# A change to a kernel

A Trainium2 kernel in raw Bass. Each change is traced through the code before it is run; then its result is given, and at the end why.

## The inputs

The reference program's inputs, by name, type and shape:

~~~text
x: float32 [16, 64, 128]
ctx_1024: float32 [16, 1601, 128]
mask_BxS2_bk0: bool [16, 1601]
L0_xattn_Wq: float32 [128, 1024]
L0_xattn_Wkv: float32 [128, 2048]
L0_xattn_Wo: float32 [1024, 128]
L0_xattn_ln1_w: float32 [128]
L0_xattn_ln1_b: float32 [128]
L0_xattn_ln2_w: float32 [128]
L0_xattn_ln2_b: float32 [128]
L0_attn_norm_w: float32 [128]
L0_attn_norm_b: float32 [128]
L0_attn_W_in: float32 [128, 256]
L0_attn_W_gate: float32 [128, 256]
L0_attn_W_dt: float32 [256, 256]
L0_attn_b_dt: float32 [256]
L0_attn_W_B: float32 [256, 16]
L0_attn_W_C: float32 [256, 16]
L0_attn_A_log: float32 [256, 16]
L0_attn_W_out: float32 [256, 128]
L0_ffn_g1: float32 [128]
L0_ffn_g2: float32 [128]
L0_ffn_Wq: float32 [128, 128]
L0_ffn_Wkc: float32 [32, 128]
L0_ffn_Wvc: float32 [32, 128]
L0_ffn_Wo: float32 [128, 128]
L0_ffn_Wr: float32 [8, 128]
L0_ffn_expert_bias: float32 [8]
L0_ffn_sW1: float32 [128, 128]
L0_ffn_sW2: float32 [128, 128]
L0_ffn_sW3: float32 [128, 128]
L0_ffn_eW1: float32 [8, 128, 128]
L0_ffn_eW2: float32 [8, 128, 128]
L0_ffn_eW3: float32 [8, 128, 128]
L1_xattn_g1: float32 [128]
L1_xattn_b1: float32 [128]
L1_xattn_g2: float32 [128]
L1_xattn_b2: float32 [128]
L1_xattn_Wq: float32 [128, 1024]
L1_xattn_Wkv: float32 [128, 2048]
L1_xattn_Wout: float32 [1024, 128]
L1_attn_in_proj_w: float32 [512, 128]
L1_attn_conv_w: float32 [256, 1, 4]
L1_attn_conv_b: float32 [256]
L1_attn_A_log: float32 [4]
L1_attn_dt_w: float32 [4, 256]
L1_attn_dt_b: float32 [4]
L1_attn_B_w: float32 [256, 256]
L1_attn_C_w: float32 [256, 256]
L1_attn_D: float32 [4]
L1_attn_ln_w: float32 [256]
L1_attn_ln_b: float32 [256]
L1_attn_out_proj_w: float32 [128, 256]
L1_ffn_w_gate: float32 [352, 128]
L1_ffn_w_up: float32 [352, 128]
L1_ffn_w_down: float32 [128, 352]
~~~

## The kernel

This version passes the check below. Parts that the changes do not touch are left out, as marked.

~~~python
from contextlib import ExitStack
import numpy as np
import concourse.bass as bass
from concourse import mybir
F32 = mybir.dt.float32
F16 = mybir.dt.float16
BF16 = mybir.dt.bfloat16
U8 = mybir.dt.uint8
U32 = mybir.dt.uint32
I32 = mybir.dt.int32
ALU = mybir.AluOpType
ACT = mybir.ActivationFunctionType
AX = mybir.AxisListType
P = 128
B, L, D = 16, 64, 128
TOK = B * L
NT = TOK // P
PAIRS = B // 2
S = 1601
# ... lines 20 to 24 left out
HL = H * L
# ... lines 26 to 29 left out
FT = -(-FI // P)
# ... lines 31 to 38 left out
    def __init__(self, eng, sem, base=0):
        self.eng, self.sem, self.base, self.n = eng, sem, base, 0
# ... lines 41 to 79 left out
def constants(nc, glob, name):
    ident, fold = glob["ident"], glob["fold"]
    made = glob["sem"](f"{name}_made")
    with nc.Block() as block:
        @block.gpsimd
        def _(pool):
            pool.memset(ident[:, :], 0.0).then_inc(made, 1)
            pool.wait_ge(made, 1)
            pool.affine_select(out=ident[:, :], in_=ident[:, :], compare_op=ALU.not_equal, fill=1.0, base=0,
                               pattern=[[-1, P]], channel_multiplier=1).then_inc(made, 1)
            pool.wait_ge(made, 2)
            pool.affine_select(out=fold[:, :], in_=ident[:, :], compare_op=ALU.not_equal, fill=-1.0, base=-(P - 1),
                               pattern=[[0, P]], channel_multiplier=1).then_inc(made, 1)
            pool.wait_ge(made, 3)
def cross_attention(nc, glob, name, ctx_dram, mask_dram, w_dram):
    masked = mask_dram is not None
    ident, fold, xres = glob["ident"], glob["fold"], glob["xres"]
    with ExitStack() as st:
        def sb(n, shape, dt=F32):
            return st.enter_context(nc.sbuf_tensor(f"{name}_{n}", shape, dt))
        def sem(n):
            return glob["sem"](f"{name}_{n}")
        psum = st.enter_context(nc.psum_tensor(f"{name}_psum", [P, 8, 512], F32))
# ... lines 103 to 107 left out
        vec = sb("vec", [P, 4])
# ... lines 109 to 160 left out
        def halves(pool, n):
# ... lines 162 to 166 left out
            pool.tensor_tensor(x16[:, 1, :, :], xt[:, :, :], x16[:, 0, :, :], ALU.subtract).then_inc(x16_ready, 1)
# ... lines 168 to 229 left out
        with ExitStack() as pre:
            def tmp(n, shape, dt=F32):
                return pre.enter_context(nc.sbuf_tensor(f"{name}_{n}", shape, dt))
# ... lines 233 to 268 left out
            with nc.Block() as block:
                @block.sync
                def _(sp):
                    q, kv, o = w_dram["Wq"], w_dram["Wkv"], w_dram["Wo"]
                    for k, n in enumerate(("w1", "b1", "w2", "b2")):
                        sp.dma_start(vec[:, k:k + 1], w_dram[n].rearrange("(d o) -> d o", o=1)).then_inc(vec_in, 16)
# ... lines 275 to 332 left out
                def _(act):
                    for n in range(N_PREP):
                        if n in by_act:
                            act.wait_ge(prep_ready, n + 1)
                            out, src = copy_of(n, by_act[n])
                            act.activation(out, src, ACT.Copy).then_inc(prep_act, 1)
                        elif n == LATX:
                            act.wait_ge(prep_ready, n + 1)
                            act.activation(latT_hi[:, :], slot_of(n), ACT.Copy).then_inc(latT_hi_ready, 1)
                        elif n in halved:
                            act.wait_ge(prep_ready, n + 1)
                            k = halved[n] - 1
                            act.activation(heads_of(qk_hi[k // 2], 8 * (k % 2)), by_heads(n), ACT.Copy).then_inc(qk_hi_ready, 1)
                            if k == 1:
                                act.wait_ge(lnT_ready, 1)
                                act.activation(lnT_hi[:, :], lnT[:, :], ACT.Copy).then_inc(lnT_hi_ready, 1)
                @block.gpsimd
                def _(pool):
# ... lines 351 to 364 left out
                    pool.tensor_tensor(lat_lo[:, 0, :, :], latx[:, :, :], lat_hi[:, 0, :, :], ALU.subtract).then_inc(lat16_ready, 1)
                @block.vector
                def _(v):
# ... lines 368 to 400 left out
                    v.tensor_tensor(latT_lo[:, :], slot_of(LATX), latT_hi[:, :], ALU.subtract).then_inc(latT_lo_ready, 1)
                    for n in halved:
                        k = halved[n] - 1
                        v.wait_ge(qk_hi_ready, k + 1)
                        v.tensor_tensor(heads_of(qk_lo[k // 2], 8 * (k % 2)), by_heads(n), heads_of(qk_hi[k // 2], 8 * (k % 2)),
                                        ALU.subtract).then_inc(qk_lo_ready, 1)
                        if k == 1:
                            v.wait_ge(lnT_hi_ready, 1)
                            v.tensor_tensor(lnT_lo[:, :], lnT[:, :], lnT_hi[:, :], ALU.subtract).then_inc(prep_done, 1)
# ... lines 410 to 412 left out
        attention_loop(nc, glob, name, st, sb, sem, psum, locals(), mask_dram, context_stats, context_normal)
# ... lines 414 to 418 left out
def attention_loop(nc, glob, name, st, sb, sem, psum, held, mask_dram, context_stats, context_normal):
    ident, xres = glob["ident"], glob["xres"]
# ... lines 421 to 424 left out
    NC_ = HL // P
# ... lines 426 to 531 left out
        def ready(self, item, bank=1):
            return 2 * (base_items(self.i, self.par, self.first, 0) + self.index[item]) + 1 + bank
        def free(self, item, bank=1):
# ... lines 535 to 540 left out
        def ready(self, item, bank=1):
# ... lines 542 to 564 left out
    def queries_part(a, bank, aux, q, k):
        src = aux[:, 512 * bank:512 * bank + 512].rearrange("p (c h k l) -> p c h k l", h=2, k=2, l=L)[:, :, :, k, :]
        c = (a % 2) * (NC_ // 2) + bank * (NC_ // 4)
        if k == 0:
            dst = q[a // 2][0][:, c:c + NC_ // 4, :].rearrange("p c (h l) -> p c h l", l=L)
        else:
            dst = q[:, (a // 2) * HL + c * P:(a // 2) * HL + (c + NC_ // 4) * P].rearrange("p (c h l) -> p c h l", h=2, l=L)
# ... lines 572 to 586 left out
    with nc.Block() as block:
# ... lines 588 to 800 left out
        def _(act):
            def parts(at, item):
# ... lines 803 to 809 left out
                for bank in range(2):
# ... lines 811 to 813 left out
                    high, src = queries_part(a, bank, at.place(item), q_hi, 0)
                    act.activation(high, src, ACT.Copy, scale=Q_UNIT).then_inc(hi_ready, 1)
            def probabilities(u, at):
# ... lines 817 to 824 left out
                act.activation(p_hi[r][rows, :], score[r][rows, :], ACT.Exp, scale=SCORE_UNIT, **bias).then_inc(p_hi_ready, 1)
                act.activation(score[r][rows, :], score[r][rows, :], ACT.Exp, scale=SCORE_UNIT, **bias).then_inc(p32_ready, 1)
# ... lines 827 to 830 left out
            def body(at):
# ... lines 832 to 838 left out
                act.activation(sum_c[:, 0:8, at.par, :], acc[0].rearrange("p (h l) -> p h l", l=L), ACT.Copy).then_inc(sum_out, 1)
            every(act, before, body)
        @block.gpsimd
        def _(pool):
            def low(whole, lo, hi):
                return pool.tensor_tensor(lo, whole, hi, ALU.subtract)
            def later_high(at):
# ... lines 846 to 848 left out
                for half in range(2):
                    for s in range(2):
                        dst, src = later_part(s, q_hi, half)
                        pool.tensor_copy(dst, src).then_inc(hi_ready, 2)
# ... lines 853 to 939 left out
        def _(v):
# ... lines 941 to 949 left out
            def consume(at, item):
                kind, a = item
                aux = at.place(item)
                if kind == "q":
                    for bank in range(2):
                        v.wait_ge(hi_ready, at.n * HI_PARTS + 2 * a + bank + 1)
                        (hi, src), (lo, _) = (queries_part(a, bank, aux, q, 0) for q in (q_hi, q_lo))
                        v.scalar_tensor_tensor(lo, src, Q_UNIT, hi, ALU.mult, ALU.subtract).then_inc(aux_free, 1)
# ... lines 958 to 981 left out
                elif kind == "turn":
# ... lines 983 to 987 left out
                    v.tensor_tensor(shift_rows[:, :, 0, :], shift[:, :, :], turned, ALU.subtract)
                    v.tensor_tensor(shift[:, :, :], shift[:, :, :], turned, ALU.subtract).then_inc(aux_free, 2)
                    v.wait_ge(aux_free, at.free(item))
                    v.tensor_tensor(shift_rows[:, :, 1, :], shift[:, :, :], shift_rows[:, :, 0, :], ALU.subtract).then_inc(shift_ready, 1)
# ... lines 992 to 1019 left out
            def body(at):
                for u in range(STEPS):
                    j, r = u // 2, u % RING
                    rows = slice(0, TAIL if j == CT else P)
                    v.wait_ge(p32_ready, at.half + u + 1)
                    v.tensor_tensor(p_lo[r][rows, :], score[r][rows, :], p_hi[r][rows, :], ALU.subtract).then_inc(p_lo_ready, 1)
# ... lines 1026 to 1058 left out
def selective_scan(nc, glob, w):
    name, ident, xres = "ssm", glob["ident"], glob["xres"]
    DI, N = 256, 16
# ... lines 1062 to 1064 left out
    CW = TOK // HALVES
    with ExitStack() as st:
        def sb(n, shape, dt=F32):
            return st.enter_context(nc.sbuf_tensor(f"{name}_{n}", shape, dt))
        def sem(n):
            return glob["sem"](f"{name}_{n}")
        psum = st.enter_context(nc.psum_tensor(f"{name}_psum", [P, 8, 512], F32))
        slot = [psum[:, 2 * k:2 * k + 2, :].rearrange("p a b -> p (a b)") for k in range(4)]
        vec, b_dt = sb("vec", [P, 2]), sb("b_dt", [P, KH])
# ... lines 1074 to 1080 left out
        xnT = sb("xnT", [P, TOK])
        gate, dt, dtz = ([sb(f"{n}{k}", [P, TOK]) for k in range(KH)] for n in ("gate", "dt", "dtz"))
        pick, bc = sb("pick", [2 * N, N, P]), sb("bc", [2 * N, TOK])
        bc_dram = glob["bc_dram"]
        c_row = [sb(f"c_row{q}", [P, TOK]) for q in range(2)]
        state = [[sb(f"state{q}{k}", [P, TOK]) for k in range(KH)] for q in range(2)]
        read = [[sb(f"read{q}{k}", [P, TOK]) for k in range(KH)] for q in range(2)]
        drive = [sb(f"drive{k}", [P, TOK]) for k in range(KH)]
        b_wide, drive_p = sb("b_wide", [P, TOK]), sb("drive_p", [P, TOK])
# ... lines 1090 to 1102 left out
        decay = [psum[:, 6 + c, :] for c in range(HALVES)]
        def half(c):
            return slice(c * CW, (c + 1) * CW)
# ... lines 1106 to 1118 left out
        with nc.Block() as block:
            @block.sync
            def _(sp):
# ... lines 1122 to 1126 left out
                for k, n in enumerate(("norm_w", "norm_b")):
                    sp.dma_start(vec[:, k:k + 1], w[n].rearrange("(d o) -> d o", o=1)).then_inc(vec_in, 16)
# ... lines 1129 to 1134 left out
                for s in range(N):
                    if s > 1:
                        sp.wait_ge(read_ready, (s - 1) * KH)
                    if s % 2 == 0 and s + 2 < N:
                        if s:
                            sp.wait_ge(drive_p_ready, s // 2)
                        sp.dma_start(b_wide[:, :], bc_dram[s + 2:s + 3, :].to_broadcast([P, TOK])).then_inc(b_in, 16)
                    sp.dma_start(c_row[s % 2][:, :], bc_dram[N + s:N + s + 1, :].to_broadcast([P, TOK])).then_inc(c_in[s % 2], 16)
# ... lines 1143 to 1160 left out
            def _(pe):
                def product(dst, parts, made):
                    for c in range(HALVES):
                        for n, (a, b) in enumerate(parts):
                            ins = pe.matmul(dst[:, half(c)], a, b[:, half(c)], start=n == 0, stop=n == len(parts) - 1)
                    ins.then_inc(made, 1)
# ... lines 1167 to 1184 left out
                for k in range(KH):
                    product(slot[1 + k], [(W_fold[:, k * P:(k + 1) * P], xnT)], dt_made)
                product(slot[3][0:2 * N, :], [(W_fold[:, DI:WIDE], xnT)], bc_made)
                for k in range(KH):
                    if k == 1:
                        pe.wait_ge(dt_exp, 1)
                    product(slot[k], [(W_in[:, k * P:(k + 1) * P], xnT)], z_made)
                def rows(o):
# ... lines 1193 to 1198 left out
                    product(b_row, [(pick[:, o.s, :], bc)], b_ready)
# ... lines 1200 to 1207 left out
                for k in range(KH):
                    pe.wait_ge(dtz_ready, k + 1)
                    product(slot[k], [(W_gate[:, k * P:(k + 1) * P], xnT)], gate_made)
# ... lines 1211 to 1226 left out
            def _(act):
                act.activation(pick[:, :, :], ident[0:2 * N, 0:N].unsqueeze(2).to_broadcast([2 * N, N, P]), ACT.Copy).then_inc(pick_ready, 1)
                act.wait_ge(in_turned, 1)
                act.activation(W_inT[:, :], slot[2][:, 0:DI], ACT.Copy).then_inc(inT_ready, 1)
# ... lines 1231 to 1233 left out
                act.activation(W_fold[:, :], slot[3][:, 0:WIDE], ACT.Copy).then_inc(fold_ready, 1)
                act.wait_ge(vec_in, 48)
                act.wait_ge(turned, 1)
                act.activation(xnT[:, :], slot[0], ACT.Identity, scale=vec[:, 0:1], bias=vec[:, 1:2]).then_inc(xnT_ready, 1)
# ... lines 1238 to 1241 left out
                act.activation(bc[:, :], slot[3][0:2 * N, :], ACT.Copy).then_inc(bc_ready, 1)
# ... lines 1243 to 1247 left out
                def body(o):
                    for k in range(KH):
                        if o.first:
                            act.wait_ge(dt_ready, k + 1)
                        for c in range(HALVES):
                            if not (o.first and k == 0):
                                act.wait_ge(state_ready, o.states(k, c - 1))
                            act.activation(decay[c], dt[k][:, half(c)], ACT.Exp, scale=A[:, k, o.s:o.s + 1]).then_inc(decay_ready, 1)
                    if o.first:
                        for k in range(KH):
                            act.wait_ge(gate_made, k + 1)
                            act.activation(gate[k][:, :], slot[k], ACT.Copy).then_inc(gate_copied, 1)
# ... lines 1260 to 1264 left out
            def _(v):
# ... lines 1266 to 1268 left out
                for x, r in ((xn, r2), (u, r1)):
                    for t in range(NT):
                        ins = v.tensor_scalar(x[:, t, :], xres[:, t, :], mv[:, t, 0:1], r[:, t:t + 1], ALU.subtract, ALU.mult)
# ... lines 1272 to 1314 left out
def expert_block(nc, glob, w):
    name, ident, xres = "moe", glob["ident"], glob["xres"]
    NE, TOP, NH, DK = 8, 2, 4, 32
    Q, K4, VR, O, UP, GATED, DOWN = 0, 1, 2, 3, 4, 4 + 1 + NE, 4 + 2 * (1 + NE)
    NW = 4 + 3 * (1 + NE)
    GT = 4
    GROUPS = NT // GT
    WR = DK + NE
    WT_ITEMS = [range(0, UP)] + [range(k, min(k + 8, NW)) for k in range(UP, NW, 8)]
    with ExitStack() as st:
        def sb(n, shape, dt=F32):
            return st.enter_context(nc.sbuf_tensor(f"{name}_{n}", shape, dt))
        def sem(n):
            return glob["sem"](f"{name}_{n}")
# ... lines 1329 to 1334 stand in the diff
        r1, r2 = roots[:, 0, :], roots[:, 1, :]
        u, nx, xf = sb("u", [P, NT, D]), sb("nx", [P, NT, D]), sb("xf", [P, NT, D])
        nxT, qT, k4T, xfT = (sb(n, [P, TOK]) for n in ("nxT", "qT", "k4T", "xfT"))
        vals = sb("vals", [P, NT, 2, DK])
        mxs, sums = ([sb(f"{n}{g}", [P, GT, NH]) for g in range(GROUPS)] for n in ("mxs", "sums"))
        less, probs = ([sb(f"{n}{g}", [P, GT, NH, L]) for g in range(GROUPS)] for n in ("less", "probs"))
        probsT = [sb(f"probsT{g}", [P, GT, NH // 2, P]) for g in range(GROUPS)]
        heads_outT = [sb(f"heads_outT{g}", [P, GT * P]) for g in range(GROUPS)]
        lg, rw = sb("lg", [P, NT, NE]), sb("rw", [P, NT, NE])
        col = [sb(f"col{k}", [P, NT]) for k in range(4)]
        best, place = sb("best", [P, NT, 8]), sb("place", [P, NT, 8], U32)
        placef, eq = sb("placef", [P, NT, TOP]), [sb(f"eq{k}", [P, NT, NE]) for k in range(TOP)]
# ... lines 1347 to 1353 stand in the diff
            sem(n) for n in ("q_made", "k_made", "v_made", "q_ready", "k_ready", "v_ready", "s_made", "less_ready", "exp_ready", "probs_ready",
                             "pT_made", "pT_ready", "ho_made", "ho_ready", "o_made", "x1_ready"))
        pT_ready_v = sem("pT_ready_v")
        (xf_ready, xf_turned, xfT_ready, lg_made, lg_read, rw_less, rw_exp, top_less, top_exp, comb_ready) = (
# ... lines 1358 to 1363 stand in the diff
            @block.sync
            def _(sp):
                sp.dma_start(W[:, Q, :], w["Wq"]).then_inc(heads_in, 16)
                for h in range(NH):
                    sp.dma_start(W[DK * h:DK * h + DK, K4, :], w["Wkc"]).then_inc(heads_in, 16)
                sp.dma_start(W[0:DK, VR, :], w["Wvc"]).then_inc(heads_in, 16)
                sp.dma_start(W[DK:WR, VR, :], w["Wr"]).then_inc(heads_in, 16)
                sp.dma_start(W[:, O, :], w["Wo"]).then_inc(heads_in, 16)
                for k, n in enumerate(("g1", "g2")):
                    sp.dma_start(vec[:, k:k + 1], w[n].rearrange("(d o) -> d o", o=1)).then_inc(heads_in, 16)
                for at, s, e, loaded in ((UP, "sW1", "eW1", up_in), (GATED, "sW3", "eW3", gated_in), (DOWN, "sW2", "eW2", down_in)):
                    sp.dma_start(W[:, at, :], w[s]).then_inc(loaded, 16)
                    sp.dma_start(W[:, at + 1:at + 1 + NE, :], w[e].rearrange("e f d -> f e d")).then_inc(loaded, 16)
                sp.dma_start(bias_r[:, :], w["expert_bias"].rearrange("(o e) -> o e", o=1).to_broadcast([P, NE])).then_inc(bias_in, 16)
            HEADS_IN = 16 * (2 + 1 + NH + 3)
# ... lines 1379 to 1386 stand in the diff
                    for c in range(2):
                        cols = slice(c * 512, c * 512 + 512)
                        ins = pe.matmul(dst[:, cols], lhs, rhs[:, cols], start=True, stop=True)
                    ins.then_inc(made, 1)
                def weights(n, dst):
                    for k, j in enumerate(WT_ITEMS[n]):
                        rows = WR if j == VR else P
                        ins = pe.transpose(dst[:, k * P:k * P + rows], W[0:rows, j, :], ident[0:rows, 0:rows])
# ... lines 1395 to 1403 left out
                pe.wait_ge(wt_ready, 1)
                pe.wait_ge(nxT_ready, 1)
                product(slot[2], WT[:, Q, :], nxT, q_made)
                product(slot[3], WT[:, K4, :], nxT, k_made)
# ... lines 1408 to 1410 left out
                for t in range(NT):
                    for b in range(2):
                        own = slice(t * P + L * b, t * P + L * b + L)
                        for h in range(NH):
                            r = slice(DK * h, DK * h + DK)
                            ins = pe.matmul(psum[L * b:L * b + L, h, t * L:(t + 1) * L], qT[r, own], k4T[r, own], start=True, stop=True)
                ins.then_inc(s_made, 1)
                for t in range(NT):
                    for b in range(2):
                        for r in (slice(0, L), slice(L, P)):
                            ins = pe.matmul(slot[2][r, (2 * t + b) * DK:(2 * t + b + 1) * DK], nxT[:, t * P + L * b:t * P + L * b + L], WT[:, VR, 0:DK],
                                            start=True, stop=True)
                ins.then_inc(v_made, 1)
                for n in range(1, len(WT_ITEMS)):
# ... lines 1425 to 1427 left out
                    if n > 2:
                        pe.wait_ge(wt_ready, n - 1)
# ... lines 1430 to 1437 left out
                def values(g):
                    pe.wait_ge(wt_ready, len(WT_ITEMS))
                    pe.wait_ge((pT_ready, pT_ready_v)[g], 1)
                    for t in range(GT):
                        for b in range(2):
                            for h in range(NH):
                                r = slice(L * (h % 2), L * (h % 2) + L)
                                ins = pe.matmul(psum[DK * h:DK * h + DK, 4 + g, t * P + L * b:t * P + L * b + L], vals[r, g * GT + t, b, :],
                                                probsT[g][r, t, h // 2, L * b:L * b + L], start=True, stop=True)
                    ins.then_inc(ho_made, 1)
                def project(g):
                    pe.wait_ge(ho_ready, g + 1)
                    for t in range(GT):
                        ins = pe.matmul(psum[:, 6 + g, t * P:(t + 1) * P], heads_outT[g][:, t * P:(t + 1) * P], WT[:, O, :], start=True, stop=True)
                    ins.then_inc(o_made, 1)
                turn(0)
                values(0)
                turn(1)
                project(0)
                values(1)
                project(1)
# ... lines 1459 to 1491 stand in the diff
                    items = WT_ITEMS[n]
                    act.wait_ge(wt_made, n + 1)
                    if n == 0:
                        act.activation(WT[:, 0:VR, :].rearrange("p j d -> p (j d)"), src[:, 0:VR * P], ACT.Copy)
                        act.activation(WT[:, VR, 0:WR], src[:, VR * P:VR * P + WR], ACT.Copy)
                        act.activation(WT[:, O, :], src[:, O * P:(O + 1) * P], ACT.Copy).then_inc(wt_ready, 1)
                    else:
                        act.activation(WT[:, items[0]:items[-1] + 1, :].rearrange("p j d -> p (j d)"), src[:, 0:len(items) * P], ACT.Copy).then_inc(wt_ready, 1)
                def exps(g):
                    act.wait_ge(less_ready, g + 1)
                    act.activation(less[g][:, :, :, :], less[g][:, :, :, :], ACT.Exp, scale=float(1.0 / np.sqrt(np.float32(DK)))).then_inc(exp_ready, 1)
                weights(0, slot[0])
                act.wait_ge(turned, 1)
                act.activation(nxT[:, :], slot[1], ACT.Copy, scale=vec[:, 0:1]).then_inc(nxT_ready, 1)
                act.wait_ge(q_made, 1)
                act.activation(qT[:, :], slot[2], ACT.Copy).then_inc(q_ready, 1)
                act.wait_ge(v_made, 1)
                act.activation(vals[:, :, :, :].rearrange("p t b d -> p (t b d)"), slot[2][:, 0:2 * NT * DK], ACT.Copy).then_inc(v_ready, 1)
# ... lines 1510 to 1512 left out
                for n in range(2, len(WT_ITEMS)):
                    weights(n, slot[2 + n % 2])
                act.wait_ge(pT_made, 1)
                act.activation(probsT[0][:, :, :, :].rearrange("p t k c -> p (t k c)"), slot[0], ACT.Copy).then_inc(pT_ready, 1)
                for g in range(GROUPS):
# ... lines 1518 to 1524 stand in the diff
                        act.activation(rw[:, :, :], lg[:, :, :], ACT.Exp).then_inc(rw_exp, 1)
                        act.wait_ge(top_less, 1)
                        act.activation(col[1][:, :], col[0][:, :], ACT.Exp).then_inc(top_exp, 1)
                    act.wait_ge(up_made, e + 1)
# ... lines 1529 to 1534 stand in the diff
                normal_stats(v, steps, xres, stats, mv)
                twice_normal(v, steps, mv, roots, rt, rv, RMS_EPS)
                for t in range(NT):
                    ins = v.tensor_scalar(nx[:, t, :], xres[:, t, :], mv[:, t, 0:1], r2[:, t:t + 1], ALU.subtract, ALU.mult)
                ins.then_inc(norm_ready, 1)
                for t in range(NT):
                    steps.mark(v.tensor_scalar(u[:, t, :], xres[:, t, :], mv[:, t, 0:1], r1[:, t:t + 1], ALU.subtract, ALU.mult))
# ... lines 1542 to 1545 left out
                for g in range(GROUPS):
                    steps.link(v.tensor_reduce(mxs[g][:, :, :], scores(g), AX.X, ALU.max))
                    v.tensor_tensor(less[g][:, :, :, :], scores(g), mxs[g][:, :, :].unsqueeze(3).to_broadcast(blocks), ALU.subtract).then_inc(less_ready, 1)
# ... lines 1549 to 1555 left out
                for g in range(GROUPS):
                    v.wait_ge(o_made, g + 1)
                    part = u[:, g * GT:(g + 1) * GT, :].rearrange("p t d -> p (t d)")
                    v.tensor_tensor(part, part, psum[:, 6 + g, :], ALU.add).then_inc(x1_ready, 1)
# ... lines 1560 to 1563 left out
                steps.link(v.scalar_tensor_tensor(rv[:, 0, :], rv[:, 0, :], RMS_EPS, var, ALU.add, ALU.add))
                rsqrt(v, steps, r1, rv[:, 0, :], rt[:, 0, :])
                for t in range(NT):
                    ins = v.tensor_scalar(xf[:, t, :], u[:, t, :], r1[:, t:t + 1], None, ALU.mult)
                ins.then_inc(xf_ready, 1)
                wide = [P, NT, NE]
# ... lines 1570 to 1578 stand in the diff
                        v.wait_ge(res_ready, 1)
                        res = xres[:, :, :].rearrange("p t d -> p (t d)")
                        v.tensor_tensor(res, res, slot[2], ALU.add).then_inc(added, 1)
                        return
                    v.wait_ge(added, e)
                    for t in range(NT):
# ... lines 1585 to 1590 stand in the diff
                v.wait_ge(lg_made, 1)
                v.wait_ge(bias_in, 16)
                logits = slot[3][:, 0:NT * NE].rearrange("p (t e) -> p t e", e=NE)
                v.tensor_tensor(lg[:, :, :], logits, bias_r[:, :].unsqueeze(1).to_broadcast(wide), ALU.add).then_inc(lg_read, 1)
                v.wait_ge(lg_read, 1)
                steps.link(v.tensor_reduce(col[0][:, :], lg[:, :, :], AX.X, ALU.max))
                v.tensor_tensor(lg[:, :, :], lg[:, :, :], col[0][:, :].unsqueeze(2).to_broadcast(wide), ALU.subtract).then_inc(rw_less, 1)
# ... lines 1598 to 1606 left out
                v.tensor_tensor(col[0][:, :], best[:, :, 1], best[:, :, 0], ALU.subtract).then_inc(top_less, 1)
# ... lines 1608 to 1613 left out
                steps.link(v.tensor_scalar(col[2][:, :], col[1][:, :], 1.0, None, ALU.add))
                steps.link(v.reciprocal(col[2][:, :], col[2][:, :]))
                steps.link(v.tensor_tensor(col[3][:, :], col[1][:, :], col[2][:, :], ALU.mult))
                for k in range(TOP):
                    steps.mark(v.tensor_tensor(eq[k][:, :, :], eq[k][:, :, :], col[2 + k][:, :].unsqueeze(2).to_broadcast(wide), ALU.mult))
                steps.wait()
# ... lines 1620 to 1629 stand in the diff
    for g in (1, 2):
        r = slice(32 * g, 32 * g + 32)
        steps.mark(v.tensor_tensor(rest[r, :], src[r, :], parts[r, :], ALU.subtract))
    steps.wait()
    for g in (1, 2):
        r = slice(32 * g, 32 * g + 32)
        ins = steps.mark(v.tensor_copy(parts[r, :], rest[r, :]))
    steps.wait()
    r = slice(64, 96)
    steps.link(v.tensor_tensor(rest[r, :], rest[r, :], parts[r, :], ALU.subtract))
    v.tensor_copy(parts[r, :], rest[r, :]).then_inc(ready, 1)
def state_space_block(nc, glob, w, w_next):
    name, ident, xres = "ssd", glob["ident"], glob["xres"]
    DI, NH, DC = 256, 4, 4
    KH = DI // P
    IN, OUT, BW, CW = 0, 4, 6, 10
    NW = 14
    DW = NW * P
    PR = NT // 2
    with ExitStack() as st:
        def sb(n, shape, dt=F32):
            return st.enter_context(nc.sbuf_tensor(f"{name}_{n}", shape, dt))
        def sem(n):
            return glob["sem"](f"{name}_{n}")
        psum = st.enter_context(nc.psum_tensor(f"{name}_psum", [P, 8, 512], F32))
        slot = [psum[:, 2 * k:2 * k + 2, :].rearrange("p a b -> p (a b)") for k in range(4)]
        W, WT, dtw, dtwT = sb("W", [P, NW, P]), sb("WT", [P, NW, P]), sb("dtw", [NH, DI]), sb("dtwT", [P, KH, NH])
# ... lines 1657 to 1659 left out
        until, after, unseen = sb("until", [P, P]), sb("after", [P, P]), sb("unseen", [P, P])
        stats, mv = sb("stats", [P, NT, 6]), sb("mv", [P, NT, 2])
        r1, rt, rv = (sb(n, [P, NT]) for n in ("r1", "rt", "rv"))
        u, uT = sb("u", [P, NT, D]), sb("uT", [P, TOK])
        xc, xs, zs = ([sb(f"{n}{k}", [P, TOK]) for k in range(KH)] for n in ("xc", "xs", "zs"))
        bT, cT = ([sb(f"{n}{k}", [P, TOK]) for k in range(KH)] for n in ("bT", "cT"))
# ... lines 1666 to 1671 left out
        yl, yg = ([sb(f"{n}{k}", [P, TOK]) for k in range(KH)] for n in ("yl", "yg"))
        DOWN = 2 * FT * D
        WB = (DOWN + FI) // FBLOCK
        Wall = sb("Wall", [P, DOWN + FI])
# ... lines 1676 to 1680 left out
        turned_at = (psum[:, 1, :], psum[:, 3, :], psum[:, 5, :])
        (matrices_in, vectors_in, steps_v, steps_p, masks_ready, norm_ready, wt_made, wt_ready, turned, uT_ready, x_made, z_made, conv_steps,
         conv_ready, xs_ready, zs_ready, b_made, c_made, bc_ready_a, bc_ready_v, dt_made, dneg_ready, dt_exp, dt_ln, A_exp) = (
            sem(n) for n in ("matrices_in", "vectors_in", "steps_v", "steps_p", "masks_ready", "norm_ready", "wt_made", "wt_ready", "turned", "uT_ready", "x_made",
# ... lines 1685 to 1691 left out
        def place(t, h):
            k = ((h % 2) * 2 + t) * 2 + h // 2
            return slice(k * P, k * P + P)
        with nc.Block() as block:
            @block.sync
            def _(sp):
# ... lines 1698 to 1705 left out
                for dst, n in ((ln_w, "ln_w"), (ln_b, "ln_b")):
                    sp.dma_start(dst[:, :], w[n].rearrange("(k p) -> p k", p=P), allow_slow_non_contiguous=True).then_inc(vectors_in, 16)
                for dst, n in ((dt_b, "dt_b"), (A, "A_log"), (skip, "D")):
                    sp.dma_start(dst[:, :], w[n].rearrange("(o h) -> o h", o=1).to_broadcast([P, NH])).then_inc(vectors_in, 16)
# ... lines 1710 to 1714 left out
                sp.dma_start(Wall[:, DOWN:DOWN + FI], w_next["w_down"]).then_inc(next_in, 16)
# ... lines 1716 to 1735 left out
            def _(pe):
# ... lines 1737 to 1750 left out
                def product(dst, parts, made):
                    for c in range(2):
                        cols = slice(c * 512, c * 512 + 512)
                        for n, (a, b) in enumerate(parts):
                            ins = pe.matmul(dst[:, cols], a, b[:, cols], start=n == 0, stop=n == len(parts) - 1)
                    ins.then_inc(made, 1)
                keep_clock(pe, slot[3], ident, 5)
                pe.wait_ge(wt_ready, 3)
                pe.wait_ge(uT_ready, 1)
                product(slot[3], [(WT[:, IN, :], uT)], x_made)
                product(slot[0], [(WT[:, IN + 1, :], uT)], x_made)
                product(slot[1], [(WT[:, IN + 2, :], uT)], z_made)
                product(slot[2], [(WT[:, IN + 3, :], uT)], z_made)
                pe.wait_ge(xs_ready, 2)
                for m in range(KH):
                    product(slot[(3, 0)[m]], [(WT[:, BW + 2 * m + k, :], xs[k]) for k in range(KH)], b_made)
                pe.wait_ge(zs_ready, 2)
                for m in range(KH):
                    product(slot[(1, 2)[m]], [(WT[:, CW + 2 * m + k, :], xs[k]) for k in range(KH)], c_made)
# ... lines 1770 to 1794 left out
                def pairs(n):
# ... lines 1796 to 1799 left out
                    for t in range(2):
                        cols = slice((2 * n + t) * P, (2 * n + t + 1) * P)
                        for h in range(NH):
                            r = slice(L * (h % 2), L * (h % 2) + L)
                            ins = pe.matmul(slot[3][:, place(t, h)], bT[h // 2][r, cols], cT[h // 2][r, cols], start=True, stop=True)
                    ins.then_inc(g_made, 1)
                def outputs(n):
# ... lines 1807 to 1811 left out
                    for t in range(2):
                        for h in range(NH):
                            ins = pe.matmul(psum[:, 2 * (n % 2), t * DI + h * L:t * DI + (h + 1) * L], mix[n % 2][:, place(t, h)],
# ... lines 1815 to 1829 left out
                for t in range(FT):
                    ins = pe.transpose(turned_at[2][0:FWIDTH[t], t * P:(t + 1) * P], Wall[:, DOWN + t * P:DOWN + t * P + FWIDTH[t]], ident[:, :])
# ... lines 1832 to 1841 left out
                for t in range(NT):
                    for k in range(KH):
                        ins = pe.matmul(slot[0][:, t * P:(t + 1) * P], yg[k][:, t * P:(t + 1) * P], WT[:, OUT + k, :], start=k == 0, stop=k == KH - 1)
                ins.then_inc(out_made, 1)
            @block.scalar
            def _(act):
# ... lines 1848 to 1850 left out
                act.activation(WT[:, 0:6, :].rearrange("p j d -> p (j d)"), slot[0][:, 0:6 * P], ACT.Copy).then_inc(wt_ready, 1)
                act.activation(dtwT[:, :, :].rearrange("p k h -> p (k h)"), slot[0][:, 6 * P:6 * P + KH * NH], ACT.Copy).then_inc(wt_ready, 1)
                act.wait_ge(turned, 1)
                act.activation(uT[:, :], slot[2], ACT.Copy).then_inc(uT_ready, 1)
# ... lines 1855 to 1861 left out
                act.activation(bT[0][:, :], slot[3], ACT.Copy).then_inc(bc_ready_a, 1)
                act.wait_ge(c_made, 1)
                act.activation(cT[0][:, :], slot[1], ACT.Copy).then_inc(bc_ready_a, 1)
# ... lines 1865 to 1868 left out
                for g in range(2):
                    act.wait_ge(xtok_made, g + 1)
                    act.activation(xtok[:, 4 * g:4 * g + 4, :, :].rearrange("p t h c -> p (t h c)"), slot[g], ACT.Copy).then_inc(xtok_ready, 1)
# ... lines 1872 to 1877 left out
                act.activation(gateT[:, :], turned_at[0][:, 0:FI], ACT.Copy)
                act.activation(upT[:, :], turned_at[1][:, 0:FI], ACT.Copy)
                for t in range(FT):
                    ins = act.activation(downT[0:FWIDTH[t], t, :], turned_at[2][0:FWIDTH[t], t * P:(t + 1) * P], ACT.Copy)
                ins.then_inc(wq_out, 1)
                for k in range(KH):
                    act.wait_ge(y_turned, k + 1)
                    act.activation(yl[k][:, :], slot[2 + k], ACT.Identity, scale=ln_w[:, k:k + 1], bias=ln_b[:, k:k + 1]).then_inc(yl_ready, 1)
            @block.vector
            def _(v):
# ... lines 1888 to 1892 left out
                for t in range(NT):
                    ins = v.tensor_scalar(u[:, t, :], xres[:, t, :], mv[:, t, 0:1], r1[:, t:t + 1], ALU.subtract, ALU.mult)
                ins.then_inc(norm_ready, 1)
                v.wait_ge(wt_made, 2)
                v.tensor_copy(WT[:, BW:NW, :].rearrange("p j d -> p (j d)"), slot[1]).then_inc(wt_ready, 1)
                v.wait_ge(vectors_in, VECTORS_IN)
                for k in range(KH):
                    v.wait_ge(x_made, k + 1)
                    src = slot[(3, 0)[k]].rearrange("p (b l) -> p b l", l=L)
                    dst = xc[k][:, :].rearrange("p (b l) -> p b l", l=L)
                    steps.link(v.tensor_scalar(dst, src, conv_w[:, k, DC - 1:DC], None, ALU.mult))
                    for s in range(1, DC):
                        ins = v.scalar_tensor_tensor(dst[:, :, s:L], src[:, :, 0:L - s], conv_w[:, k, DC - 1 - s:DC - s], dst[:, :, s:L], ALU.mult, ALU.add)
# ... lines 1906 to 1934 left out
                for half in range(2):
                    ts = slice(4 * half, 4 * half + 4)
# ... lines 1937 to 1939 left out
                def sums(n):
# ... lines 1941 to 1943 left out
                    v.tensor_tensor(yt[:, 2 * n:2 * n + 2, :].rearrange("p t c -> p (t c)"), psum[:, 2 * (n % 2), :],
# ... lines 1945 to 1960 left out
                for t in range(NT):
                    ins = v.tensor_scalar(yn[:, t, :], yt[:, t, :], mv[:, t, 0:1], r1[:, t:t + 1], ALU.subtract, ALU.mult)
# ... lines 1963 to 1970 left out
def quantize(v, steps, x, big, xn, scale, rinv):
    shape = list(x.shape)
    steps.link(v.tensor_reduce(scale, x, AX.X, ALU.max, apply_absolute_value=True))
    steps.link(v.tensor_scalar(scale, scale, 1.0 / 6.0, 1e-12, ALU.mult, ALU.max))
    steps.link(v.reciprocal(rinv, scale))
# ... lines 1976 to 1980 left out
    steps.link(v.tensor_tensor(xn, xn, big, ALU.subtract))
    return v.tensor_tensor(x, xn, scale.unsqueeze(2).to_broadcast(shape), ALU.mult)
def fp4_block(nc, glob):
    name, ident, xres = "fp4", glob["ident"], glob["xres"]
# ... lines 1985 to 1989 left out
    HB = max(GT * FI, UT * D) // FBLOCK
    with ExitStack() as st:
        def sb(n, shape, dt=F32):
            return st.enter_context(nc.sbuf_tensor(f"{name}_{n}", shape, dt))
        def sem(n):
            return glob["sem"](f"{name}_{n}")
        psum = st.enter_context(nc.psum_tensor(f"{name}_psum", [P, 8, 512], F32))
        slot = [psum[:, 2 * k:2 * k + 2, :].rearrange("p a b -> p (a b)") for k in range(4)]
# ... lines 1998 to 2001 left out
        scale, rinv = sb("scale", [P, HB]), sb("rinv", [P, HB])
        act_gate = [sb(f"act_gate{k}", [P, FI]) for k in range(2)]
        h, hT = sb("h", [P, NT, FI]), [sb(f"hT{k}", [P, FT, P]) for k in range(2)]
        (steps_v, u_ready, u_turned, uT_ready, gate_made, up_made, gate_ready, h_ready, hq_ready, h_turned, hT_ready, out_made) = (
            sem(n) for n in ("steps_v", "u_ready", "u_turned", "uT_ready", "gate_made", "up_made", "gate_ready", "h_ready", "hq_ready",
                             "h_turned", "hT_ready", "out_made"))
        with nc.Block() as block:
            @block.tensor
            def _(pe):
# ... lines 2011 to 2015 left out
                def up(t):
# ... lines 2017 to 2021 left out
                    pe.matmul(psum[:, 2 * (t % 2), 0:FI], left, gateT[:, :], start=True, stop=True).then_inc(gate_made, 1)
                    pe.matmul(psum[:, 2 * (t % 2) + 1, 0:FI], left, upT[:, :], start=True, stop=True).then_inc(up_made, 1)
                def down(t):
                    if t % GT == 0:
                        pe.wait_ge(hq_ready, t // GT + 1)
                    if t > 1:
                        pe.wait_ge(hT_ready, t - 1)
                    for k in range(FT):
                        ins = pe.transpose(psum[0:FWIDTH[k], 4 + t % 2, k * P:(k + 1) * P], h[:, t, k * P:k * P + FWIDTH[k]], ident[:, :])
                    ins.then_inc(h_turned, 1)
                def product(t):
                    pe.wait_ge(hT_ready, t + 1)
                    for k in range(FT):
                        ins = pe.matmul(slot[3][:, t * P:(t + 1) * P], hT[t % 2][0:FWIDTH[k], k, :], downT[0:FWIDTH[k], k, :],
                                        start=k == 0, stop=k == FT - 1)
                    ins.then_inc(out_made, 1)
# ... lines 2038 to 2051 left out
            def _(act):
                def turned(g):
                    act.wait_ge(u_turned, g + 1)
                    act.activation(uT[g][:, :], psum[:, 4 + g, :], ACT.Copy).then_inc(uT_ready, 1)
                turned(0)
                for t in range(NT):
# ... lines 2058 to 2062 left out
                    act.activation(act_gate[t % 2][:, :], psum[:, 2 * (t % 2), 0:FI], ACT.Silu).then_inc(gate_ready, 1)
                for t in range(NT):
# ... lines 2065 to 2068 left out
                    act.activation(hT[t % 2][0:FREST, FT - 1, :], psum[0:FREST, 4 + t % 2, (FT - 1) * P:FT * P], ACT.Copy).then_inc(hT_ready, 1)
            @block.vector
            def _(v):
# ... lines 2072 to 2084 left out
                for t in range(NT):
                    v.wait_ge(gate_ready, t + 1)
                    v.wait_ge(up_made, t + 1)
                    v.tensor_tensor(h[:, t, :], act_gate[t % 2][:, :], psum[:, 2 * (t % 2) + 1, 0:FI], ALU.mult).then_inc(h_ready, 1)
# ... lines 2089 to 2094 left out
def perceiver(nc, ins, out):
    with ExitStack() as ctx:
        taken = []
        glob = {"sem": lambda n: taken.append(nc.alloc_semaphore(n)) or taken[-1]}
        for n, shape in (("ident", [P, P]), ("fold", [P, P]), ("xres", [P, NT, D])):
            glob[n] = ctx.enter_context(nc.sbuf_tensor(n, shape, F32))
        xres = glob["xres"]
        glob["bc_dram"] = nc.dram_tensor("ssm_bc_rows", (32, TOK), F32, kind="Internal").ap()
        glob["kept_rows"] = nc.dram_tensor("context_rows", (B, P, 2, KT, D), F16, kind="Internal").ap()
        x_in, x_out = glob["sem"]("x_in"), glob["sem"]("x_out")
# ... lines 2105 to 2129 left out
        for n, shape in (("gateT", [P, FI]), ("upT", [P, FI]), ("downT", [P, FT, D])):
            glob[n] = ctx.enter_context(nc.sbuf_tensor(f"fp_{n}", shape, F32))
# ... lines 2132 to 2144 left out
    arrays, ins = {}, {}
# ... lines 2146 to 2148 left out
        ins[name] = nc.dram_tensor(f"in_{name}", a.shape, mybir.dt.from_np(a.dtype), kind="ExternalInput").ap()
# ... lines 2150 to 2153 left out
~~~

## The check

Each version is built for the chip and then run in the instruction-level simulator with its race detector on. The run must end, and the outputs must be finite and agree with the reference within bounds. A version can fail by a data race, a semaphore race, a deadlock, NaN or inf, wrong values, a read of memory that it has not written, or a refusal by the build. The simulator fills memory that was never written with NaN and refuses most reads of bytes that still belong to an earlier tile.

## Change 1, to the kernel above

~~~diff
--- before.py
+++ after.py
@@ -1329,6 +1329,7 @@
         psum = st.enter_context(nc.psum_tensor(f"{name}_psum", [P, 8, 512], F32))
         slot = [psum[:, 2 * k:2 * k + 2, :].rearrange("p a b -> p (a b)") for k in range(4)]
         W, WT = sb("W", [P, NW, D]), sb("WT", [P, NW, D])
+        W_hi, W_lo = (sb(n, [P, NW - UP, D], F16) for n in ("W_hi", "W_lo"))
         vec, bias_r = sb("vec", [P, 2]), sb("bias_r", [P, NE])
         stats, mv = sb("stats", [P, NT, 6]), sb("mv", [P, NT, 2])
         roots, rt, rv = (sb(n, [P, 2, NT]) for n in ("roots", "rt", "rv"))
@@ -1347,7 +1348,10 @@
         number, numberf = sb("number", [P, NE], I32), sb("numberf", [P, NE])
         comb = sb("comb", [P, NT, NE])
         act_a = [sb(f"act_a{k}", [P, TOK]) for k in range(2)]
-        hid = [sb(f"hid{k}", [P, TOK]) for k in range(2)]
+        HIDDEN = 3
+        LATE = HIDDEN - 1
+        hid, hid_hi, hid_lo = ([sb(f"{n}{k}", [P, TOK], dt) for k in range(HIDDEN)] for n, dt in (("hid", F32), ("hid_hi", F16), ("hid_lo", F16)))
+        xf_hi, xf_lo = sb("xf_hi", [P, TOK], F16), sb("xf_lo", [P, TOK], F16)
         (counted, heads_in, up_in, gated_in, down_in, bias_in, steps_v, norm_ready, turned, wt_made, wt_ready, nxT_ready) = (
             sem(n) for n in ("counted", "heads_in", "up_in", "gated_in", "down_in", "bias_in", "steps_v", "norm_ready", "turned", "wt_made", "wt_ready", "nxT_ready"))
         (q_made, k_made, v_made, q_ready, k_ready, v_ready, s_made, less_ready, exp_ready, probs_ready, pT_made, pT_ready, ho_made, ho_ready, o_made, x1_ready) = (
@@ -1358,6 +1362,8 @@
             sem(n) for n in ("xf_ready", "xf_turned", "xfT_ready", "lg_made", "lg_read", "rw_less", "rw_exp", "top_less", "top_exp", "comb_ready"))
         (up_made, gated_made, silu_ready, hid_ready, down_made, added, res_ready) = (
             sem(n) for n in ("up_made", "gated_made", "silu_ready", "hid_ready", "down_made", "added", "res_ready"))
+        W_hi_ready, W_lo_ready, xf_hi_ready, xf_lo_ready, hid_hi_ready, hid_lo_ready = (
+            sem(n) for n in ("W_hi_ready", "W_lo_ready", "xf_hi_ready", "xf_lo_ready", "hid_hi_ready", "hid_lo_ready"))
         def scores(g):
             return psum[:, 0:NH, g * GT * L:(g + 1) * GT * L].rearrange("p h (t c) -> p t h c", c=L)
         with nc.Block() as block:
@@ -1379,8 +1385,21 @@
             @block.gpsimd
             def _(pool):
                 pool.iota(number[:, :], pattern=[[1, NE]], base=0, channel_multiplier=0).then_inc(counted, 1)
+                for n in range(1, len(WT_ITEMS)):
+                    k = slice(WT_ITEMS[n][0], WT_ITEMS[n][-1] + 1)
+                    k16 = slice(k.start - UP, k.stop - UP)
+                    pool.wait_ge(wt_ready, n + 1)
+                    pool.tensor_copy(W_hi[:, k16, :], WT[:, k, :]).then_inc(W_hi_ready, 1)
+                    pool.wait_ge(W_hi_ready, n)
+                    pool.tensor_tensor(W_lo[:, k16, :], WT[:, k, :], W_hi[:, k16, :], ALU.subtract).then_inc(W_lo_ready, 1)
                 pool.wait_ge(x1_ready, GROUPS)
                 pool.tensor_tensor(xres[:, :, :], xres[:, :, :], u[:, :, :], ALU.add).then_inc(res_ready, 1)
+                for e in range(NE + 1):
+                    pool.wait_ge(hid_hi_ready, e + 1)
+                    if e >= HIDDEN:
+                        pool.wait_ge(down_made, e - HIDDEN + 1)
+                    h = e % HIDDEN
+                    pool.tensor_tensor(hid_lo[h][:, :], hid[h][:, :], hid_hi[h][:, :], ALU.subtract).then_inc(hid_lo_ready, 1)
             @block.tensor
             def _(pe):
                 def product(dst, lhs, rhs, made):
@@ -1459,33 +1478,53 @@
                 keep_clock(pe, slot[1], ident, 28)
                 pe.wait_ge(xf_ready, 1)
                 for t in range(NT):
-                    ins = pe.transpose(slot[0][:, t * P:(t + 1) * P], xf[:, t, :], ident[:, :])
+                    ins = pe.transpose(slot[3][:, t * P:(t + 1) * P], xf[:, t, :], ident[:, :])
                 ins.then_inc(xf_turned, 1)
                 keep_clock(pe, slot[1], ident, 5)
-                pe.wait_ge(xfT_ready, 1)
+                pe.wait_ge(xf_hi_ready, 2)
+                pe.wait_ge(W_lo_ready, len(WT_ITEMS) - 1)
+                def expert(dst, at, made):
+                    at = at - UP
+                    cols = [slice(c * 512, c * 512 + 512) for c in range(2)]
+                    for c in cols:
+                        pe.matmul(dst[:, c], W_hi[:, at, :], xf_hi[:, c], start=True, stop=False)
+                    for c in cols:
+                        pe.matmul(dst[:, c], W_lo[:, at, :], xf_hi[:, c], start=False, stop=False)
+                    if at == 0:
+                        pe.wait_ge(xf_lo_ready, 2)
+                    for c in cols:
+                        ins = pe.matmul(dst[:, c], W_hi[:, at, :], xf_lo[:, c], start=False, stop=True)
+                    ins.then_inc(made, 1)
                 def down(e):
-                    pe.wait_ge(hid_ready, e + 1)
+                    pe.wait_ge(hid_lo_ready, e + 1)
                     if e == 1:
                         pe.wait_ge(lg_read, 1)
                     if e > 1:
                         pe.wait_ge(added, e - 1)
+                    h_hi, h_lo = hid_hi[e % HIDDEN], hid_lo[e % HIDDEN]
+                    w_hi, w_lo = (x[:, DOWN - UP + e, :] for x in (W_hi, W_lo))
                     for t in range(NT):
-                        ins = pe.matmul(slot[2 + e % 2][:, t * P:(t + 1) * P], hid[e % 2][:, t * P:(t + 1) * P], WT[:, DOWN + e, :], start=True, stop=True)
+                        out, tokens = slot[2 + e % 2][:, t * P:(t + 1) * P], slice(t * P, (t + 1) * P)
+                        pe.matmul(out, h_hi[:, tokens], w_hi, start=True, stop=False)
+                        pe.matmul(out, h_hi[:, tokens], w_lo, start=False, stop=False)
+                        ins = pe.matmul(out, h_lo[:, tokens], w_hi, start=False, stop=True)
                     ins.then_inc(down_made, 1)
                 for e in range(NE + 1):
                     if e:
                         pe.wait_ge(silu_ready, e)
-                    product(slot[0], WT[:, UP + e, :], xfT, up_made)
+                    expert(slot[0], UP + e, up_made)
                     if e:
                         pe.wait_ge(hid_ready, e)
-                    product(slot[1], WT[:, GATED + e, :], xfT, gated_made)
+                    expert(slot[1], GATED + e, gated_made)
                     if e == 0:
+                        pe.wait_ge(xfT_ready, 2)
                         for t in range(NT):
                             ins = pe.matmul(slot[3][:, t * NE:(t + 1) * NE], xfT[:, t * P:(t + 1) * P], WT[:, VR, DK:WR], start=True, stop=True)
                         ins.then_inc(lg_made, 1)
-                    else:
-                        down(e - 1)
-                down(NE)
+                    elif e >= LATE:
+                        down(e - LATE)
+                for e in range(NE + 1 - LATE, NE + 1):
+                    down(e)
             @block.scalar
             def _(act):
                 def weights(n, src):
@@ -1518,7 +1557,16 @@
                     act.wait_ge(ho_made, g + 1)
                     act.activation(heads_outT[g][:, :], psum[:, 4 + g, :], ACT.Copy).then_inc(ho_ready, 1)
                 act.wait_ge(xf_turned, 1)
-                act.activation(xfT[:, :], slot[0], ACT.Copy, scale=vec[:, 1:2]).then_inc(xfT_ready, 1)
+                for c in range(2):
+                    act.activation(xf_hi[:, 512 * c:512 * c + 512], psum[:, 6 + c, :], ACT.Copy, scale=vec[:, 1:2]).then_inc(xf_hi_ready, 1)
+                for c in range(2):
+                    act.wait_ge(xf_lo_ready, c + 1)
+                    act.activation(xfT[:, 512 * c:512 * c + 512], psum[:, 6 + c, :], ACT.Copy, scale=vec[:, 1:2]).then_inc(xfT_ready, 1)
+                def high(e):
+                    act.wait_ge(hid_ready, e + 1)
+                    if e >= HIDDEN:
+                        act.wait_ge(down_made, e - HIDDEN + 1)
+                    act.activation(hid_hi[e % HIDDEN][:, :], hid[e % HIDDEN][:, :], ACT.Copy).then_inc(hid_hi_ready, 1)
                 for e in range(NE + 1):
                     if e == 1:
                         act.wait_ge(rw_less, 1)
@@ -1529,6 +1577,9 @@
                     if e > 1:
                         act.wait_ge(hid_ready, e - 1)
                     act.activation(act_a[e % 2][:, :], slot[0], ACT.Silu).then_inc(silu_ready, 1)
+                    if e:
+                        high(e - 1)
+                high(NE)
             @block.vector
             def _(v):
                 steps = Steps(v, steps_v)
@@ -1570,9 +1621,9 @@
                 def hidden(e):
                     v.wait_ge(silu_ready, e + 1)
                     v.wait_ge(gated_made, e + 1)
-                    if e > 1:
-                        v.wait_ge(down_made, e - 1)
-                    v.tensor_tensor(hid[e % 2][:, :], act_a[e % 2][:, :], slot[1], ALU.mult).then_inc(hid_ready, 1)
+                    if e >= HIDDEN:
+                        v.wait_ge(hid_lo_ready, e - HIDDEN + 1)
+                    v.tensor_tensor(hid[e % HIDDEN][:, :], act_a[e % 2][:, :], slot[1], ALU.mult).then_inc(hid_ready, 1)
                 def add(e):
                     v.wait_ge(down_made, e + 1)
                     if e == 0:
@@ -1585,6 +1636,10 @@
                         ins = v.scalar_tensor_tensor(xres[:, t, :], slot[2 + e % 2][:, t * P:(t + 1) * P], comb[:, t, e - 1:e], xres[:, t, :],
                                                      ALU.mult, ALU.add)
                     ins.then_inc(added, 1)
+                for c in range(2):
+                    v.wait_ge(xf_hi_ready, c + 1)
+                    v.scalar_tensor_tensor(xf_lo[:, 512 * c:512 * c + 512], psum[:, 6 + c, :], vec[:, 1:2], xf_hi[:, 512 * c:512 * c + 512],
+                                           ALU.mult, ALU.subtract).then_inc(xf_lo_ready, 1)
                 hidden(0)
                 v.wait_ge(counted, 1)
                 steps.mark(v.tensor_copy(numberf[:, :], number[:, :]))
@@ -1620,10 +1675,12 @@
                 v.tensor_tensor(comb[:, :, :], eq[0][:, :, :], eq[1][:, :, :], ALU.add).then_inc(comb_ready, 1)
                 for e in range(1, NE + 1):
                     hidden(e)
-                    if e == 2:
+                    if e == LATE + 1:
                         v.wait_ge(comb_ready, 1)
-                    add(e - 1)
-                add(NE)
+                    if e >= LATE:
+                        add(e - LATE)
+                for e in range(NE + 1 - LATE, NE + 1):
+                    add(e)
                 v.wait_ge(added, NE + 1)
 def three_parts(v, steps, src, parts, rest, high, ready):
     v.wait_ge(high, 1)
~~~

### Trace

1. Hunks in order.
- h1: adds `W_hi`, `W_lo` as [P, NW-UP, D] F16.
- h2: `hid` goes from 2 to 3 buffers (`HIDDEN = 3`, `LATE = 2`); adds `hid_hi`, `hid_lo` (3 each, F16) and `xf_hi`, `xf_lo` (F16).
- h3: adds six semaphores.
- h4: Pool splits WT items 1 and up into high and low halves, and later makes `hid_lo` for each expert.
- h5: PE turns xf into slot[3] (banks 6, 7) instead of slot[0], takes new waits, runs `expert` with three F16 products, a new `down`, and lags `down` by two.
- h6: ACT makes `xf_hi`, then `xfT` by halves, and gains `high(e)`.
- h7: ACT calls `high(e - 1)` after each silu, and `high(NE)` at the end.
- h8: V's `hidden` uses modulo 3 and waits on `hid_lo_ready`.
- h9: V makes `xf_lo`.
- h10: V's adds lag by two.

2. Space and indices. NW = 4 + 27 = 31 and UP = 4, so W_hi is 27·128·2 = 6912 B per partition. Growth is 13824 (W halves) + 4096 (third hid) + 12288 (hid halves) + 4096 (xf halves) = 34304 B. The printed tensors of this block were about 102 KB plus 8 KB of hid; with the growth about 145 KB, against about 208 KiB usable. Outer tensors are few KB each where printed, so there is room. WT_ITEMS is [0..3], [4..11], [12..19], [20..27], [28..30], five items; `k16` is 0:8, 8:16, 16:24, 24:27, covering all 27. GATED-UP = 9 and DOWN-UP = 18, so the largest index is 18 + 8 = 26. In range.

3. Who writes W halves before the first read? Pool: `pool.wait_ge(wt_ready, n + 1)`, with ACT incrementing `wt_ready` once per item, so n = 1 waits 2 and n = 4 waits 5. The W_hi copy is followed by `pool.wait_ge(W_hi_ready, n)`, which makes the same-engine read safe. PE has `pe.wait_ge(W_lo_ready, len(WT_ITEMS) - 1)` = 4, and W_lo item n follows W_hi item n. All operands are SBUF, legal for Pool, and F32 minus F16 into F16 is a subtract Pool can do. Pool's waits depend on ACT only, so its later `x1_ready` wait is merely delayed.

4. Is slot[3] free for the xf transposes? Banks 6 and 7 were written by `project(g)` and read by V's `psum[:, 6 + g, :]` add, which precedes the xf computation; PE waits `xf_ready`. The xf values derive from u after those adds, through linked steps and lines partly left out; the printed `steps.link` chain reads the resulting variance. The weight turns in slot[3] ended before `pe.wait_ge(wt_ready, len(WT_ITEMS))`. Nothing else printed reads these banks then.

5. Can ACT and V meet in one bank while reading xf? The Trainium skill's PSUM page says that even two reads by different engines in one bank and quadrant collide. ACT: hi0 on bank 6 (count 1), hi1 on bank 7 (count 2), then `act.wait_ge(xf_lo_ready, c + 1)` before re-reading each bank. V: lo0 on bank 6 after count 1, lo1 on bank 7 after count 2. While V reads 6, ACT reads 7 or waits; while V reads 7, ACT reads 6. ACT's read of 7 needs lo count 2. Disjoint at all times.

6. V's xf_lo instruction: `v.scalar_tensor_tensor(xf_lo[...], psum[:, 6 + c, :], vec[:, 1:2], xf_hi[...], ALU.mult, ALU.subtract)` has one PSUM tensor and one SBUF tensor, all starting at partition 0, output F16 in SBUF. Legal. Has `vec` landed for V? V is behind ACT's xf_hi, which itself reads `vec[:, 1:2]`, behind the PE turn. PE's wait on `heads_in` is in left-out lines; the earlier ACT scale by `vec[:, 0:1]` rests on the same load. No new exposure is printed.

7. Slot[3] reuse: PE writes the logits after `pe.wait_ge(xfT_ready, 2)`, and xfT half c came after xf_lo half c, so both readers are done. `down(1)` writes slot[3] after `lg_read`. `down(0)` writes slot[2], whose readers (heads_outT copies) preceded `project`. Slot[0]'s first expert write comes after the `probsT[0]` copy, held by `pT_ready`.

8. Accumulation. In `expert` bank 0 and bank 1 each get start, middle, stop; the starts are in different banks, so neither clears the other's bits. In `down`, four 128-column groups share a bank, but each group's three matmuls are consecutive, so a later `start=True` clears bits only of finished groups. Both operands are F16 and output is F32. The product lo·lo is dropped, an error around 2^-22 relative, harmless. Should xf_lo be late, `if at == 0: pe.wait_ge(xf_lo_ready, 2)` holds the first use; V needs nothing from PE for it beyond the turn.

9. Buffer reuse in the ring of three. hid[e%3] rewritten at e = 3: `v.wait_ge(hid_lo_ready, 1)`, so Pool finished expert 0, and Pool itself had waited on ACT's `hid_hi_ready`, so both readers are done. hid_hi[0] at e = 3: ACT waits down_made 1, i.e. down(0). hid_lo[0] likewise on Pool. At e = 8: hid waits hid_lo 6, the halves wait down_made 6, which is down(5), same slot 2. PE waits only `hid_lo_ready`, but that increment follows Pool's wait on `hid_hi_ready`, so hid_hi is covered.

10. Deadlock, first trips. PE e=0: up, gated, logits. ACT silu0; V hidden(0), then routing, which needs ACT's rw_exp and top_exp; ACT gives those at e=1 before waiting up_made 2, so no knot. PE e=1: silu 1, hid 1, no down. ACT silu1, then high(0) with hid 1. Pool lo 1. V hidden(1). PE e=2: gated2, down(0) needing lo 1. V e=2: hidden(2), add(0) needing down 1 and `res_ready`. PE e=3: down(1) needs lo 2; high(1) ran after silu2. V e=3: hidden(3) needs lo 1, then `comb_ready`, then add(1), the first add that reads comb.

11. Middle, e=5: PE down(3) needs lo 4 (high(3) after silu4, needing hid 4 and down_made 1) and added 2 (add(1) at V e=3). V hidden(5) needs lo 3; add(3) needs down 4. No cycle.

12. Last: PE e=8 down(6) needs added 5 (add(4), V e=6). ACT e=8: silu8, high(7) with hid 8 and down 5. V e=8: hidden(8), lo 6, then add(6) with down 7. PE down(7): lo 8, added 6. ACT high(8): hid 9, down 6; Pool lo 9; down(8) needs added 7, which is add(6). Then add(7), add(8), ending added = 9. The adds alternate slots 2 and 3, and `added, e - 1` keeps PE off the slot V still reads. It drains.

13. Each new semaphore has one incrementing engine, and waits are monotone. The six extra semaphores fit unless left-out code is near the limit; the total cannot be formed.

14. Weighing: no fault found. The riskiest access is the shared reading of banks 6 and 7 by ACT and V, closed by `act.wait_ge(xf_lo_ready, c + 1)`; next the reuse of the F16 halves, closed by `act.wait_ge(down_made, e - HIDDEN + 1)`. The forecast is a pass, with residual doubt on unseen totals and accuracy bounds.

Verdict before the run: it passes the check (chance of passing: 88 in 100).

### Result

The version passed the check. It also gave the right result on a Trainium2 chip.

## Why change 1 passed

A near version failed with a data race:

~~~text
PsumBankConflict: PSUM bank conflict (core 0): PE WRITE(moe_psum) and the earlier Activation READ(moe_psum) both use PSUM bank 0, partitions 0-31, and nothing orders them: the earlier instruction is Activation instruction #1119 and engine PE is only synchronized with Activation instructions through #1118.
Prior Instruction I-15099 : ACT Activation out=[dt.float32@moe_xfT_set:[[1024, 128], [1, 1024]]] in=[dt.float32@moe_psum_set:[[4096, 128], [1, 1024]], 0, dt.float32@moe_vec_set+1:[[2, 128], [1, 1]], 0] func=ActivationFunctionType.Copy  update:S[moe_xfT_ready]++1
[cut]
~~~

From that version to this one (the hunks that bear on the fault; one other is left out):

~~~diff
--- before.py
+++ after.py
@@ -1479,8 +1479,8 @@
                 pe.wait_ge(xf_ready, 1)
                 for t in range(NT):
-                    ins = pe.transpose(slot[0][:, t * P:(t + 1) * P], xf[:, t, :], ident[:, :])
+                    ins = pe.transpose(slot[3][:, t * P:(t + 1) * P], xf[:, t, :], ident[:, :])
                 ins.then_inc(xf_turned, 1)
                 keep_clock(pe, slot[1], ident, 5)
-                pe.wait_ge(xf_hi_ready, 1)
+                pe.wait_ge(xf_hi_ready, 2)
                 pe.wait_ge(W_lo_ready, len(WT_ITEMS) - 1)
                 def expert(dst, at, made):
@@ -1518,5 +1518,5 @@
                     expert(slot[1], GATED + e, gated_made)
                     if e == 0:
-                        pe.wait_ge(xfT_ready, 1)
+                        pe.wait_ge(xfT_ready, 2)
                         for t in range(NT):
                             ins = pe.matmul(slot[3][:, t * NE:(t + 1) * NE], xfT[:, t * P:(t + 1) * P], WT[:, VR, DK:WR], start=True, stop=True)
@@ -1558,6 +1558,9 @@
                     act.activation(heads_outT[g][:, :], psum[:, 4 + g, :], ACT.Copy).then_inc(ho_ready, 1)
                 act.wait_ge(xf_turned, 1)
-                act.activation(xf_hi[:, :], slot[0], ACT.Copy, scale=vec[:, 1:2]).then_inc(xf_hi_ready, 1)
-                act.activation(xfT[:, :], slot[0], ACT.Copy, scale=vec[:, 1:2]).then_inc(xfT_ready, 1)
+                for c in range(2):
+                    act.activation(xf_hi[:, 512 * c:512 * c + 512], psum[:, 6 + c, :], ACT.Copy, scale=vec[:, 1:2]).then_inc(xf_hi_ready, 1)
+                for c in range(2):
+                    act.wait_ge(xf_lo_ready, c + 1)
+                    act.activation(xfT[:, 512 * c:512 * c + 512], psum[:, 6 + c, :], ACT.Copy, scale=vec[:, 1:2]).then_inc(xfT_ready, 1)
                 def high(e):
                     act.wait_ge(hid_ready, e + 1)
@@ -1634,6 +1637,8 @@
                                                      ALU.mult, ALU.add)
                     ins.then_inc(added, 1)
-                v.wait_ge(xf_hi_ready, 1)
-                v.scalar_tensor_tensor(xf_lo[:, :], slot[0], vec[:, 1:2], xf_hi[:, :], ALU.mult, ALU.subtract).then_inc(xf_lo_ready, 1)
+                for c in range(2):
+                    v.wait_ge(xf_hi_ready, c + 1)
+                    v.scalar_tensor_tensor(xf_lo[:, 512 * c:512 * c + 512], psum[:, 6 + c, :], vec[:, 1:2], xf_hi[:, 512 * c:512 * c + 512],
+                                           ALU.mult, ALU.subtract).then_inc(xf_lo_ready, 1)
                 hidden(0)
                 v.wait_ge(counted, 1)
~~~

The place that could most easily have broken is the PSUM that holds the turned xf, because ACT and V keep reading it after `xf_hi` is made.

In the near version the turn sat in `slot[0]`, banks 0 and 1. PE waited for `xf_hi_ready` and `W_lo_ready`, neither of which follows ACT's `xfT` copy, and then began the experts, whose first product writes `slot[0]`. ACT's `xfT` copy still read it. The message names that read: instruction #1119, updating `moe_xfT_ready`, with PE synchronized only through #1118, likely the `xf_hi` copy. The PE write is unnamed, likely the first matmul of `expert(slot[0], UP + e, up_made)`. The old `pe.wait_ge(xfT_ready, 1)` came only after both e = 0 products.

Now the turn lies in `slot[3]`, banks 6 and 7. The next printed PE write there is the logits product, behind `pe.wait_ge(xfT_ready, 2)`.

ACT and V would also have read one bank together in the near version (likely a collision; the printed message does not report it). `act.wait_ge(xf_lo_ready, c + 1)` now keeps them on different banks.

The rule, from the message and the Trainium skill's PSUM page: two engines on one bank and quadrant need an order, reads against reads included. The chip run gave the right result.

The trace in hindsight. Steps 5 and 7 decided it: the bank-by-bank alternation of ACT and V, and `xfT_ready` at 2 before the logits overwrite `slot[3]`.

Step 1 is false in "ACT calls `high(e - 1)` after each silu": `if e:` skips e = 0, so it follows eight of the nine, and `high(NE)` makes the ninth. Step 10 used the right order.

The other counts hold on recount: growth 34304 B, largest W index 26, at e = 8 `hid_lo_ready` 6 and `down_made` 6, and 9 adds.

Steps 4, 6 and 13 leaned on left-out lines: the variance chain, PE's `heads_in` wait and the semaphore total. The pass settles the doubts on space, semaphore count and accuracy for this check.

To carry over. When a change adds readers of a PSUM tile on a second engine, or lets TensorE start before the last reader is done, list every reader by bank and find the wait that puts each before the next writer and apart from the other engine's read.
